# A change to a kernel

A Trainium2 kernel in raw Bass. Each change is traced through the code before it is run; then its result is given, and at the end why.

## The inputs

From the reference program:

~~~python
kernel_name = 'mk_seq_postln_d1_jaxref_r8_83b021'
~~~

The reference program's inputs, by name, type and shape:

~~~text
L0_attn_embeddings: float32 [8, 512, 128]
L0_attn_W_Q: float32 [128, 128]
L0_attn_W_K: float32 [128, 128]
L0_attn_W_V: float32 [128, 128]
L0_ffn_gate_w: float32 [128, 8]
L0_ffn_gate_b: float32 [8]
L0_ffn_w1: float32 [8, 128, 512]
L0_ffn_b1: float32 [8, 512]
L0_ffn_w2: float32 [8, 512, 128]
L0_ffn_b2: float32 [8, 128]
L0_ffn_ln_g: float32 [128]
L0_ffn_ln_b: float32 [128]
~~~

## The kernel

This version passes the check below.

~~~python
from contextlib import ExitStack
import concourse.bass as bass
from concourse import mybir
F32 = mybir.dt.float32
F16 = mybir.dt.float16
BF16 = mybir.dt.bfloat16
I32 = mybir.dt.int32
U32 = mybir.dt.uint32
U8 = mybir.dt.uint8
ALU = mybir.AluOpType
ACT = mybir.ActivationFunctionType
AX = mybir.AxisListType
P = 128
GROUPS = (3, 5)
UNROLL = 8
LAG = 2
TEMPERATURE = 0.9
EPS = 1e-5
WSCALE = 64.0
MASKED = -1e30
RSQRT_MAGIC = float(0x5F3759DF)
def moe_block(nc, emb, W_Q, W_K, W_V, gate_w, gate_b, w1, b1, w2, b2, ln_g, ln_b, out):
    B, S, D = emb.shape
    E, _, F = w1.shape
    TB = S // P
    NT = B * TB
    N = NT * P
    FC = F // P
    TOPK = 2
    SCALE = float(D) ** -0.5
    assert D == P and TB == 4 and sum(GROUPS) == B and E == 8
    group_tiles, group_first, group_b0 = [], [], []
    for g, nb in enumerate(GROUPS):
        need = nb * TB * TOPK + E - 1
        group_first.append(sum(group_tiles))
        group_b0.append(sum(GROUPS[:g]))
        group_tiles.append((need + UNROLL - 1) // UNROLL * UNROLL)
    J = sum(group_tiles)
    PREFILL = J // B
    assert J % B == 0
    ROW = D + 2
    GATE, BACK = D, D + 1
    slots = nc.dram_tensor("slots", [J * P, ROW], F32, kind="Internal").ap()
    returned = nc.dram_tensor("returned", [TOPK * N + J * P, D], F32, kind="Internal").ap()
    ctx = ExitStack()
    with ctx:
        def sb(name, shape, dt=F32):
            return ctx.enter_context(nc.sbuf_tensor(name, shape, dt))
        def sem(name):
            return ctx.enter_context(nc.semaphore(name))
        ident = sb("ident", [P, P])
        ident_h = sb("ident_h", [P, P], F16)
        ident_b = sb("ident_b", [P, P], BF16)
        mask = sb("mask", [P, P], BF16)
        before = sb("before", [P, P], F16)
        ones_h = sb("ones_h", [P, P], F16)
        ones = sb("ones", [P, 64])
        expert_id = sb("expert_id", [P, E])
        wscale = sb("wscale", [P, 1])
        tile_start = sb("tile_start", [1, max(group_tiles)])
        wq, wk, wv = (sb(n, [P, D]) for n in ("wq", "wk", "wv"))
        wqkT = sb("wqkT", [P, 2 * D])
        mqk = sb("mqk", [P, D])
        x_in = sb("x_in", [P, TB, D])
        x_res = sb("x_res", [P, TB, D])
        xT = sb("xT", [P, S])
        gT = sb("gT", [P, S])
        v = sb("v", [P, TB, D])
        OFF = [P * i * (i + 1) // 2 for i in range(TB + 1)]
        probs = sb("probs", [P, OFF[TB]])
        probsT = sb("probsT", [P, OFF[TB]])
        negmax = sb("negmax", [P, NT])
        rowsum = sb("rowsum", [P, NT])
        rinv = sb("rinv", [P, TB])
        z = sb("z", [P, TB, D])
        stats = sb("stats", [P, TB, 6])
        moments = sb("moments", [P, TB, 2])
        rstd = sb("rstd", [P, TB])
        var, square = sb("var", [P, TB]), sb("square", [P, TB])
        xn = sb("xn", [P, TB, D])
        xnT = sb("xnT", [P, S])
        x1 = sb("x1", [P, NT, D])
        gw = sb("gw", [P, E])
        gb = sb("gb", [P, E])
        lng = sb("lng", [P, D])
        lnb = sb("lnb", [P, D])
        logits = sb("logits", [P, TB, E])
        top = sb("top", [P, TB, E])
        topi = sb("topi", [P, TB, E], U32)
        gap = sb("gap", [P, NT])
        egap = sb("egap", [P, NT])
        p1 = sb("p1", [P, NT])
        chosen = sb("chosen", [P, TOPK, NT, E], F16)
        NG = max(GROUPS) * TB * TOPK
        total = sb("total", [P, NG, E])
        running = sb("running", [P, NG, E])
        place = sb("place", [P, NG, E])
        padded_i = sb("padded_i", [P, E], I32)
        padded = sb("padded", [P, E])
        ends = sb("ends", [P, E])
        base = sb("base", [P, E])
        slot_f = sb("slot_f", [P, NG])
        slot_of = sb("slot_of", [P, len(GROUPS), NG], U32)
        HB = 4
        passed = sb("passed", [1, max(group_tiles), E])
        passed_n = sb("passed_n", [1, max(group_tiles)])
        expert_of = sb("expert_of", [1, LAG + J + 2], I32)
        rows = sb("rows", [P, TOPK, NT, ROW])
        W = 2 * F
        wf = sb("wf", [P, W])
        w_halves = sb("w_halves", [P, E * 2 * W], F16)
        BW, LO = F + D, 32
        bias_f = sb("bias_f", [LO + E, BW])
        bias_t = sb("bias_t", [LO + E, BW], F16)
        bias = sb("bias", [P, BW], F16)
        select = sb("select", [P, E * P], F16)
        slot_x = sb("slot_x", [P, HB, D])
        slot_meta = sb("slot_meta", [P, J, 2])
        slot_xT = sb("slot_xT", [P, 2, 2 * P], F16)
        h = sb("h", [P, 2, F])
        hh, hl = sb("hh", [P, HB, F], F16), sb("hl", [P, HB, F], F16)
        y = sb("y", [P, J, ROW])
        ya, yb = x_in, x_res
        stats2 = sb("stats2", [P, TB, 6])
        moments2 = sb("moments2", [P, TB, 2])
        rstd2 = sb("rstd2", [P, TB])
        res = probs[:, 0:2 * S].rearrange("p (i t d) -> p i t d", i=2, t=TB)
        bank = [ctx.enter_context(nc.psum_tensor(f"bank{i}", [P, 512], F32)) for i in range(8)]
        A0, A1, S01, S2, S3, T0, T1, O = bank
        score = [S01[:, 0:P], S01[:, P:3 * P], S2[:, 0:3 * P], S3[:, 0:4 * P]]
        route = T1
        psT, psH, psY = (A0, A1), (S2, S3), (T0, T1)
        const_ready = sem("const_ready")
        ones_ready = sem("ones_ready")
        w_loaded = sem("w_loaded")
        small_loaded = sem("small_loaded")
        x_in_loaded = sem("x_in_loaded")
        x_res_loaded = sem("x_res_loaded")
        ew_loaded = sem("ew_loaded")
        prefilled = sem("prefilled")
        wT_psum, wT_ready = sem("wT_psum"), sem("wT_ready")
        m_psum, m_ready = sem("m_psum"), sem("m_ready")
        xT_psum, xT_ready = sem("xT_psum"), sem("xT_ready")
        g_psum, g_ready = sem("g_psum"), sem("g_ready")
        v_psum, v_ready = sem("v_psum"), sem("v_ready")
        scores_psum, negmax_ready = sem("scores_psum"), sem("negmax_ready")
        probs_ready = sem("probs_ready")
        pT_psum, pT_act, pT_dve = sem("pT_psum"), sem("pT_act"), sem("pT_dve")
        attn_psum, attn_read = sem("attn_psum"), sem("attn_read")
        dve_step = sem("dve_step")
        xn_ready, xnT_psum, xnT_ready = sem("xn_ready"), sem("xnT_psum"), sem("xnT_ready")
        halves_ready, x1_kept = sem("halves_ready"), sem("x1_kept")
        x1b_ready = sem("x1b_ready")
        rows_copied = [sem(f"rows_copied{g}") for g in range(len(GROUPS))]
        logits_psum, logits_read = sem("logits_psum"), sem("logits_read")
        chosen_ready = sem("chosen_ready")
        route_psum, route_read = sem("route_psum"), sem("route_read")
        egap_ready = sem("egap_ready")
        dispatch_ready = sem("dispatch_ready")
        dispatched = [sem(f"dispatched{g}") for g in range(len(GROUPS))]
        ws_ready = sem("ws_ready")
        wh_ready, wl_ready = sem("wh_ready"), sem("wl_ready")
        bias_loaded, bias_ready = sem("bias_loaded"), sem("bias_ready")
        slot_loaded = [sem(f"slot_loaded{s}") for s in range(HB)]
        meta_loaded = sem("meta_loaded")
        wait_held = sem("wait_held")
        slotT_psum, slotT_ready = sem("slotT_psum"), sem("slotT_ready")
        h_psum, gelu_ready, h_split = sem("h_psum"), sem("gelu_ready"), sem("h_split")
        hh_ready = sem("hh_ready")
        y_psum, y_ready = sem("y_psum"), sem("y_ready")
        y_returned = [sem(f"y_returned{g}") for g in range(len(GROUPS))]
        pair_loaded, pair_used = sem("pair_loaded"), sem("pair_used")
        res_ready, stored = sem("res_ready"), [sem(f"stored{i}") for i in range(2)]
        NCONST = 14
        UNITS = 3
        UNIT = [(0, 1), (2,), (3,)]
        block = ctx.enter_context(nc.Block())
        emb_t = emb.rearrange("b (t p) d -> b p t d", p=P)
        out_t = out.rearrange("b (t p) d -> b p t d", p=P)
        def at(x, b, n):
            return bass.ds(b * n, n)
        @block.sync
        def _(sp):
            def batch(x, b):
                return x[b] if isinstance(b, int) else x[bass.ds(b, 1)].rearrange("a p t d -> (a p) t d")
            def copies(b, group):
                tiles = bass.ds(b * TB, TB)
                sp.wait_ge(xn_ready, b + 1)
                sp.dma_start(x1[:, tiles, :], xn[:]).then_inc(x1_kept, 16)
                sp.wait_ge(halves_ready, b + 1)
                sp.dma_start(rows[:, 1, tiles, 0:D], rows[:, 0, tiles, 0:D]).then_inc(rows_copied[group], 16)
            def load_x_in(b):
                sp.wait_ge(xT_psum, b)
                sp.dma_start(x_in[:], batch(emb_t, b)).then_inc(x_in_loaded, 16)
            def load_x_res(b):
                sp.wait_ge(attn_read, b)
                sp.dma_start(x_res[:], batch(emb_t, b)).then_inc(x_res_loaded, 16)
            def beside_step(b, group):
                load_x_in(b + 2)
                copies(b - 1, group)
                load_x_res(b + 1)
            sp.dma_start(x_in[:], emb_t[0]).then_inc(x_in_loaded, 16)
            sp.dma_start(wq[:], W_Q).then_inc(w_loaded, 16)
            sp.dma_start(wk[:], W_K).then_inc(w_loaded, 16)
            sp.dma_start(wv[:], W_V).then_inc(w_loaded, 16)
            sp.dma_start(x_res[:], emb_t[0]).then_inc(x_res_loaded, 16)
            sp.dma_start(gw[:], gate_w).then_inc(small_loaded, 16)
            for row, src, n in ((gb, gate_b, E), (lng, ln_g, D), (lnb, ln_b, D)):
                sp.dma_start(row[:], src.rearrange("(a e) -> a e", a=1).broadcast_to([P, n])).then_inc(small_loaded, 16)
            for r in (0, LO):
                sp.dma_start(bias_f[r:r + E, 0:F], b1).then_inc(bias_loaded, 16)
                sp.dma_start(bias_f[r:r + E, F:BW], b2).then_inc(bias_loaded, 16)
            load_x_in(1)
            load_x_in(2)
            load_x_res(1)
            with sp.Fori(1, GROUPS[0] + 1) as b:
                beside_step(b, 0)
            with sp.Fori(GROUPS[0] + 1, B - 2) as b:
                beside_step(b, 1)
            copies(B - 3, 1)
            load_x_res(B - 1)
            copies(B - 2, 1)
            copies(B - 1, 1)
            for g in range(len(GROUPS)):
                sp.wait_ge(dispatched[g], 16 * TOPK * GROUPS[g] * TB)
                i0, i1 = group_first[g] // UNROLL, (group_first[g] + group_tiles[g]) // UNROLL
                def slot_loads(i, first=False):
                    if not first:
                        sp.wait_ge(meta_loaded, 16 * i)
                    sp.dma_start(slot_meta[:, bass.ds(i * UNROLL, UNROLL), :],
                                 slots[bass.ds(i * (UNROLL * P), UNROLL * P), GATE:ROW]
                                 .rearrange("(j p) w -> p j w", p=P)).then_inc(meta_loaded, 16)
                    first_slot = i * (UNROLL * P) if first else sp.snap(i * (UNROLL * P))
                    for s in range(UNROLL):
                        if not first:
                            sp.wait_ge(slotT_psum, i * UNROLL + (s - HB + 1))
                            sp.sem_inc(wait_held, 1)
                        elif s >= HB:
                            sp.wait_ge(slotT_psum, s - HB + 1)
                        sp.dma_start(slot_x[:, s % HB, :], slots[bass.ds(first_slot + s * P, P), 0:D]).then_inc(slot_loaded[s % HB], 16)
                if i0 == 0:
                    slot_loads(0, first=True)
                    i0 = 1
                with sp.Fori(i0, i1) as i:
                    slot_loads(i)
            for g in range(len(GROUPS)):
                sp.wait_ge(y_returned[g], 16 * group_tiles[g])
                for b in range(group_b0[g], group_b0[g] + GROUPS[g]):
                    if b:
                        sp.wait_ge(pair_used, b)
                    for k, buf in ((0, ya), (1, yb)):
                        r0 = k * N + b * S
                        sp.dma_start(buf[:], returned[r0:r0 + S, :].rearrange("(t p) d -> p t d", p=P)).then_inc(pair_loaded, 16)
            for i in range(2):
                sp.wait_ge(stored[i], 16 * (B // 2))
        @block.tensor
        def _(pe):
            def transpose_x(b):
                pe.wait_ge(x_in_loaded, (b + 1) * 16)
                if not isinstance(b, int) or b:
                    pe.wait_ge(v_ready, b)
                for t in range(TB):
                    m = nc.tensor.transpose(A0[:, t * P:(t + 1) * P], x_in[:, t, :], ident[:])
                m.then_inc(xT_psum, 1)
            def project_g(b):
                pe.wait_ge(xT_ready, b + 1)
                nc.tensor.matmul(A0[:], mqk[:], xT[:], start=True, stop=True).then_inc(g_psum, 1)
            def project_v(b):
                pe.wait_ge(g_ready, b + 1)
                for t in range(TB):
                    m = nc.tensor.matmul(A0[:, t * P:(t + 1) * P], xT[:, t * P:(t + 1) * P], wv[:], start=True, stop=True)
                m.then_inc(v_psum, 1)
            def scores(b):
                pe.wait_ge(g_ready, b + 1)
                if not isinstance(b, int) or b:
                    pe.wait_ge(probs_ready, b * UNITS)
                for u in range(UNITS):
                    for i in UNIT[u]:
                        nc.tensor.matmul(score[i], gT[:, i * P:(i + 1) * P], xT[:, 0:(i + 1) * P], start=True, stop=False)
                        m = nc.tensor.matmul(score[i][:, i * P:(i + 1) * P], ident_b[:], mask[:], start=False, stop=True)
                    m.then_inc(scores_psum, 1)
            def transpose_probs(b, u):
                bk = (T0, T1, T0)[u]
                pe.wait_ge(probs_ready, b * UNITS + (u + 1))
                if u == 2:
                    pe.wait_ge(pT_act, b * 2 + 1)
                elif u == 0:
                    if not isinstance(b, int) or b:
                        pe.wait_ge(pT_act, b * 2)
                elif not isinstance(b, int) or b:
                    pe.wait_ge(pT_dve, b)
                o0 = OFF[UNIT[u][0]]
                for i in UNIT[u]:
                    for j in range(i + 1):
                        o = OFF[i] + j * P
                        m = nc.tensor.transpose(bk[:, o - o0:o - o0 + P], probs[:, o:o + P], ident[:])
                m.then_inc(pT_psum, 1)
            def weigh_values(b, u):
                if u == 1:
                    pe.wait_ge(pT_dve, b + 1)
                else:
                    pe.wait_ge(pT_act, b * 2 + (1 if u == 0 else 2))
                if u == 0:
                    pe.wait_ge(v_ready, b + 1)
                    if not isinstance(b, int) or b:
                        pe.wait_ge(attn_read, b)
                for i in UNIT[u]:
                    for j in range(i + 1):
                        o = OFF[i] + j * P
                        m = nc.tensor.matmul(O[:, i * P:(i + 1) * P], probsT[:, o:o + P], v[:, j, :],
                                             start=(j == 0), stop=(j == i))
                if u == UNITS - 1:
                    m.then_inc(attn_psum, 1)
            def transpose_xn(b):
                pe.wait_ge(xn_ready, b + 1)
                if not isinstance(b, int) or b:
                    pe.wait_ge(logits_read, b)
                for t in range(TB):
                    m = nc.tensor.transpose(A1[:, t * P:(t + 1) * P], xn[:, t, :], ident[:])
                m.then_inc(xnT_psum, 1)
            def gate(b):
                pe.wait_ge(xnT_ready, b + 1)
                for t in range(TB):
                    m = nc.tensor.matmul(A1[:, t * E:(t + 1) * E], xnT[:, t * P:(t + 1) * P], gw[:], start=True, stop=True)
                m.then_inc(logits_psum, 1)
            def step(b, first=False, last=False, routed=False):
                if not last:
                    transpose_x(b + 1)
                transpose_probs(b, 0)
                if routed:
                    pe.wait_ge(route_read, 1)
                transpose_probs(b, 1)
                if not last:
                    project_g(b + 1)
                weigh_values(b, 0)
                transpose_probs(b, 2)
                weigh_values(b, 1)
                if not first:
                    transpose_xn(b - 1)
                weigh_values(b, 2)
                if not first:
                    gate(b - 1)
                if not last:
                    project_v(b + 1)
                    scores(b + 1)
            def prefix_sums(g):
                last_b = group_b0[g] + GROUPS[g]
                pe.wait_ge(chosen_ready, last_b)
                pe.wait_ge(pT_dve, min(last_b + 2, B))
                t0, n = group_b0[g] * TB, GROUPS[g] * TB
                picked = chosen[:, :, t0:t0 + n, :].rearrange("p k t e -> p k (t e)")
                w = TOPK * n * E
                halves = (T1, O)
                if g:
                    pe.wait_ge(attn_read, last_b)
                else:
                    pe.wait_ge(attn_read, last_b + 2)
                nc.tensor.matmul(halves[0][:, 0:w].rearrange("p (k c) -> p k c", k=TOPK), before[:], picked, start=True, stop=True)
                nc.tensor.matmul(halves[1][:, 0:w].rearrange("p (k c) -> p k c", k=TOPK), ones_h[:], picked, start=True, stop=True).then_inc(route_psum, 1)
            pe.wait_ge(const_ready, NCONST)
            pe.wait_ge(w_loaded, 48)
            nc.tensor.transpose(A1[:, 0:P], wq[:], ident[:])
            nc.tensor.transpose(A1[:, P:2 * P], wk[:], ident[:]).then_inc(wT_psum, 1)
            transpose_x(0)
            pe.wait_ge(wT_ready, 1)
            nc.tensor.matmul(A1[:, 2 * P:3 * P], wqkT[:, 0:P], wqkT[:, P:2 * P], start=True, stop=True).then_inc(m_psum, 1)
            pe.wait_ge(m_ready, 1)
            pe.wait_ge(small_loaded, 64)
            project_g(0)
            project_v(0)
            scores(0)
            ROUTE_AT = group_b0[1] + 2
            step(0, first=True)
            with pe.Fori(1, ROUTE_AT) as b:
                step(b)
            prefix_sums(0)
            with pe.Fori(ROUTE_AT, B - 1) as b:
                step(b, routed=True)
            step(B - 1, last=True)
            transpose_xn(B - 1)
            gate(B - 1)
            prefix_sums(1)
            pe.wait_ge(wl_ready, E)
            pe.wait_ge(wh_ready, E)
            pe.wait_ge(bias_ready, 5)
            pe.wait_ge(dispatch_ready, 2)
            pe.wait_ge(logits_read, B)
            def transpose_slots(i, s):
                j = i * UNROLL + s
                pe.wait_ge(slot_loaded[s % HB], i * (UNROLL // HB * 16) + (s // HB + 1) * 16)
                if not isinstance(j, int) or j >= 2:
                    pe.wait_ge(slotT_ready, j - 1)
                src = slot_x[:, s % HB, :].bitcast(F16)
                dst = psT[s % 2][:, 0:P].bitcast(F16)
                for k in range(2):
                    m = nc.tensor.transpose(dst[:, k * P:(k + 1) * P], src[:, k * D:(k + 1) * D], ident_h[:])
                m.then_inc(slotT_psum, 1)
            def of_expert(x, col, n, offset):
                return x[:].bitcast(U8)[:, 2 * col:][:, bass.ds(offset, 2 * n)].bitcast(F16)
            def expand(i, s, e_w, e_s):
                j = i * UNROLL + s
                pe.wait_ge(slotT_ready, j + 1)
                if not isinstance(j, int) or j >= 2:
                    pe.wait_ge(gelu_ready, j - 1)
                xh, xl = slot_xT[:, s % 2, 0:P], slot_xT[:, s % 2, P:2 * P]
                for c in range(FC):
                    o = psH[s % 2][:, c * P:(c + 1) * P]
                    high = of_expert(w_halves, c * P, P, e_w)
                    nc.tensor.matmul(o, high, xh, start=True, stop=False)
                    nc.tensor.matmul(o, high, xl, start=False, stop=False)
                    nc.tensor.matmul(o, of_expert(w_halves, W + c * P, P, e_w), xh, start=False, stop=False)
                    m = nc.tensor.matmul(o, bias[:, c * P:(c + 1) * P], of_expert(select, 0, P, e_s), start=False, stop=True)
                m.then_inc(h_psum, 1)
            def contract(j, s, e_w, e_s):
                pe.wait_ge(h_split, j + 1)
                if not isinstance(j, int) or j >= 2:
                    pe.wait_ge(y_ready, j - 1)
                o = psY[s % 2][:, 0:D]
                for c in range(FC):
                    high = of_expert(w_halves, F + c * D, D, e_w)
                    h_high, h_low = hh[:, s % HB, c * P:(c + 1) * P], hl[:, s % HB, c * P:(c + 1) * P]
                    nc.tensor.matmul(o, h_high, high, start=(c == 0), stop=False)
                    nc.tensor.matmul(o, h_high, of_expert(w_halves, W + F + c * D, D, e_w), start=False, stop=False)
                    nc.tensor.matmul(o, h_low, high, start=False, stop=False)
                nc.tensor.matmul(o, of_expert(select, 0, P, e_s), bias[:, F:BW], start=False, stop=True).then_inc(y_psum, 1)
            def expert_numbers(first, n):
                _, e = nc.values_load_multi_w_load_instructions(expert_of[0:1, bass.ds(first, n)],
                                                                engines=[mybir.EngineType.PE], min_val=0, max_val=E - 1,
                                                                skip_runtime_bounds_check_because="assign() computes 0 .. E - 1")
                return [(pe.snap(x * (4 * W)), pe.snap(x * (2 * P))) for x in e]
            def body(i):
                e = expert_numbers(i * UNROLL, UNROLL + LAG)
                for s in range(UNROLL):
                    transpose_slots(i, s)
                    if not isinstance(i, int) or s >= LAG:
                        contract(i * UNROLL + s - LAG, (s - LAG) % UNROLL, *e[s])
                    expand(i, s, *e[s + LAG])
            body(0)
            with pe.Fori(1, J // UNROLL) as i:
                body(i)
            e = expert_numbers(J, LAG)
            for s in range(LAG):
                contract(J - LAG + s, (J - LAG + s) % UNROLL, *e[s])
        @block.scalar
        def _(act):
            def copy_g(b):
                act.wait_ge(g_psum, b + 1)
                nc.scalar.activation(gT[:], A0[:], ACT.Copy).then_inc(g_ready, 1)
            def copy_v(b):
                act.wait_ge(v_psum, b + 1)
                nc.scalar.activation(v[:].rearrange("p t d -> p (t d)"), A0[:], ACT.Copy).then_inc(v_ready, 1)
            def copy_xnT(b):
                act.wait_ge(xnT_psum, b + 1)
                nc.scalar.activation(xnT[:], A1[:], ACT.Copy).then_inc(xnT_ready, 1)
            def copy_probsT(b, u):
                act.wait_ge(pT_psum, b * UNITS + (u + 1))
                a, n = OFF[UNIT[u][0]], OFF[UNIT[u][-1] + 1] - OFF[UNIT[u][0]]
                nc.scalar.activation(probsT[:, a:a + n], T0[:, 0:n], ACT.Copy).then_inc(pT_act, 1)
            def exponentials(b):
                for u in range(UNITS):
                    act.wait_ge(negmax_ready, b * UNITS + (u + 1))
                    for i in UNIT[u]:
                        col = bass.ds(b * TB + i, 1)
                        m = nc.scalar.activation(probs[:, OFF[i]:OFF[i + 1]], score[i], ACT.Exp,
                                                 bias=negmax[:, col], accum_out=rowsum[:, col])
                    m.then_inc(probs_ready, 1)
            def copy_xT(b):
                act.wait_ge(xT_psum, b + 1)
                nc.scalar.activation(xT[:], A0[:], ACT.Copy).then_inc(xT_ready, 1)
            def load_expert(e):
                if not isinstance(e, int) or e:
                    act.wait_ge(wl_ready, e)
                act.dma_start(wf[:, 0:F], w1[bass.ds(e, 1)].rearrange("a p f -> (a p) f")).then_inc(ew_loaded, 16)
                act.dma_start(wf[:, F:W].rearrange("p (c d) -> p c d", c=FC),
                             w2[bass.ds(e, 1)].rearrange("a (c p) d -> p (a c) d", p=P)).then_inc(ew_loaded, 16)
            def prefill(b):
                act.dma_start(slots[bass.ds(b * (PREFILL * P), PREFILL * P), :].rearrange("(j p) w -> p j w", p=P),
                             y[:, bass.ds(b * PREFILL, PREFILL), :]).then_inc(prefilled, 16)
            def weights_high(e):
                act.wait_ge(ws_ready, e + 1)
                nc.scalar.activation(w_halves[:, bass.ds(e * (2 * W), W)], wf[:], ACT.Copy).then_inc(wh_ready, 1)
            def step(b, first=False, last=False):
                if not last:
                    copy_xT(b + 1)
                copy_probsT(b, 0)
                if not last:
                    copy_g(b + 1)
                if not first:
                    load_expert(b)
                prefill(b)
                copy_probsT(b, 2)
                if not first:
                    copy_xnT(b - 1)
                if not last:
                    copy_v(b + 1)
                    exponentials(b + 1)
                weights_high(b)
            def gate_exp(g):
                t0, n = group_b0[g] * TB, GROUPS[g] * TB
                act.wait_ge(chosen_ready, group_b0[g] + GROUPS[g])
                nc.scalar.activation(egap[:, t0:t0 + n], gap[:, t0:t0 + n], ACT.Exp,
                                     scale=1.0 / TEMPERATURE).then_inc(egap_ready, 1)
            load_expert(0)
            act.wait_ge(const_ready, NCONST)
            act.wait_ge(wT_psum, 1)
            nc.scalar.activation(wqkT[:], A1[:, 0:2 * P], ACT.Copy).then_inc(wT_ready, 1)
            act.wait_ge(m_psum, 1)
            nc.scalar.activation(mqk[:], A1[:, 2 * P:3 * P], ACT.Copy, scale=SCALE).then_inc(m_ready, 1)
            copy_xT(0)
            copy_g(0)
            copy_v(0)
            exponentials(0)
            step(0, first=True)
            ROUTE_AT = group_b0[1] + 2
            with act.Fori(1, ROUTE_AT) as b:
                step(b)
            gate_exp(0)
            with act.Fori(ROUTE_AT, B - 1) as b:
                step(b)
            step(B - 1, last=True)
            copy_xnT(B - 1)
            gate_exp(1)
            def body(i):
                for s in range(UNROLL):
                    j = i * UNROLL + s
                    act.wait_ge(slotT_psum, j + 1)
                    if not isinstance(j, int) or j >= 2:
                        act.wait_ge(h_psum, j - 1)
                    nc.scalar.activation(slot_xT[:, s % 2, :], psT[s % 2][:, 0:P].bitcast(F16), ACT.Copy).then_inc(slotT_ready, 1)
                    act.wait_ge(h_psum, j + 1)
                    if not isinstance(j, int) or j >= 2:
                        act.wait_ge(h_split, j - 1)
                    nc.scalar.activation(h[:, s % 2, :], psH[s % 2][:], ACT.Gelu, scale=1.0 / WSCALE).then_inc(gelu_ready, 1)
            body(0)
            with act.Fori(1, J // UNROLL) as i:
                body(i)
            for b in range(B):
                act.wait_ge(res_ready, b + 1)
                act.dma_start(out_t[b], res[:, b % 2]).then_inc(stored[b % 2], 16)
        @block.vector
        def _(dve):
            chain = [0]
            def link(ins):
                chain[0] += 1
                ins.then_inc(dve_step, 1)
                dve.wait_ge(dve_step, chain[0])
            def maxima(b):
                for u in range(UNITS):
                    dve.wait_ge(scores_psum, b * UNITS + (u + 1))
                    for i in UNIT[u]:
                        m = nc.vector.reduce_max(negmax[:, bass.ds(b * TB + i, 1)], score[i], AX.X, negate=True)
                    m.then_inc(negmax_ready, 1)
            def copy_probsT(b):
                dve.wait_ge(pT_psum, b * UNITS + 2)
                a, n = OFF[2], OFF[3] - OFF[2]
                nc.vector.tensor_copy(probsT[:, a:a + n], T1[:, 0:n]).then_inc(pT_dve, 1)
            def residual(b):
                dve.wait_ge(attn_psum, b + 1)
                nc.vector.reciprocal(rinv[:], rowsum[:, bass.ds(b * TB, TB)])
                dve.drain()
                dve.wait_ge(x_res_loaded, (b + 1) * 16)
                for t in range(TB):
                    m = nc.vector.scalar_tensor_tensor(out=z[:, t, :], in0=O[:, t * P:(t + 1) * P], scalar=rinv[:, t:t + 1],
                                                       in1=x_res[:, t, :], op0=ALU.mult, op1=ALU.add)
                m.then_inc(attn_read, 1)
            def rsqrt_step(i, r, variance, tmp):
                v = nc.vector
                if i == 0:
                    v.tensor_scalar(r.bitcast(I32), variance.bitcast(I32), -0.5, RSQRT_MAGIC, ALU.mult, ALU.add)
                elif i in (1, 5):
                    v.tensor_tensor(tmp, r, r, ALU.mult)
                elif i == 2:
                    v.tensor_tensor(tmp, tmp, variance, ALU.mult)
                elif i == 3:
                    v.scalar_tensor_tensor(out=tmp, in0=tmp, scalar=-10.0 / 3.0, in1=tmp, op0=ALU.add, op1=ALU.mult)
                elif i == 4:
                    v.scalar_tensor_tensor(out=r, in0=tmp, scalar=5.0, in1=r, op0=ALU.add, op1=ALU.mult)
                elif i == 6:
                    v.scalar_tensor_tensor(out=tmp, in0=tmp, scalar=-0.5 * 0.375 ** 3, in1=variance, op0=ALU.mult, op1=ALU.mult)
                else:
                    v.scalar_tensor_tensor(out=r, in0=tmp, scalar=1.5 * 0.375, in1=r, op0=ALU.add, op1=ALU.mult)
            def norm_and_choose(b, norm=True, choose=True):
                v = nc.vector
                c = b - 1
                tiles, ctiles = (bass.ds(x * TB, TB) for x in (b, c))
                if norm:
                    dve.wait_ge(attn_read, b + 1)
                    for t in range(TB):
                        v.bn_stats(stats[:, t, :], z[:, t, :])
                if choose:
                    dve.wait_ge(logits_psum, b)
                    v.tensor_tensor(logits[:], A1[:, 0:TB * E].rearrange("p (t e) -> p t e", t=TB),
                                    gb[:].rearrange("p (a e) -> p a e", a=1).broadcast_to([P, TB, E]), ALU.add).then_inc(logits_read, 1)
                dve.drain()
                if norm:
                    for t in range(TB):
                        v.bn_aggr(moments[:, t, :], stats[:, t, :])
                if choose:
                    for t in range(TB):
                        v.max(top[:, t, :], logits[:, t, :])
                dve.drain()
                if norm:
                    v.tensor_scalar(var[:].rearrange("p (t a) -> p t a", a=1), moments[:, :, 1:2], EPS, None, ALU.add)
                if choose:
                    for t in range(TB):
                        v.max_index(topi[:, t, :], top[:, t, :], logits[:, t, :])
                    v.tensor_tensor(gap[:, ctiles].rearrange("p (t a) -> p t a", a=1), top[:, :, 1:2], top[:, :, 0:1], ALU.subtract)
                dve.drain()
                if norm:
                    rsqrt_step(0, rstd[:], var[:], square[:])
                if choose:
                    for k in range(TOPK):
                        m = v.tensor_tensor(chosen[:, k, ctiles, :],
                                            expert_id[:].rearrange("p (a e) -> p a e", a=1).broadcast_to([P, TB, E]),
                                            topi[:, :, k:k + 1].broadcast_to([P, TB, E]), ALU.is_equal)
                    m.then_inc(chosen_ready, 1)
                if norm:
                    for i in range(1, 8):
                        dve.drain()
                        rsqrt_step(i, rstd[:], var[:], square[:])
                    dve.drain()
                    if not isinstance(b, int) or b:
                        dve.wait_ge(xnT_psum, b)
                        dve.wait_ge(x1_kept, b * 16)
                    for t in range(TB):
                        m = v.tensor_scalar(xn[:, t, :], z[:, t, :], moments[:, t, 0:1], rstd[:, t:t + 1],
                                            ALU.subtract, ALU.mult)
                    m.then_inc(xn_ready, 1)
                    dve.drain()
                    halves = rows[:].bitcast(F16)
                    v.tensor_copy(halves[:, 0, tiles, 0:D], xn[:])
                    dve.drain()
                    v.tensor_tensor(halves[:, 0, tiles, D:2 * D], xn[:], halves[:, 0, tiles, 0:D], ALU.subtract).then_inc(halves_ready, 1)
            def step(b, first=False, last=False):
                copy_probsT(b)
                residual(b)
                if not last:
                    maxima(b + 1)
                norm_and_choose(b, choose=not first)
            def split_biases():
                dve.wait_ge(bias_loaded, 64)
                v, low = nc.vector, slice(LO, LO + E)
                v.tensor_scalar(bias_f[low, :], bias_f[low, :], WSCALE, None, ALU.mult).then_inc(bias_ready, 1)
                v.tensor_scalar(bias[0:E, :], bias_f[0:E, :], WSCALE, None, ALU.mult).then_inc(bias_ready, 1)
                dve.wait_ge(bias_ready, 2)
                v.tensor_copy(bias_t[low, :], bias_f[low, :]).then_inc(bias_ready, 1)
                dve.wait_ge(bias_ready, 3)
                v.tensor_tensor(bias[low, :], bias_f[low, :], bias_t[low, :], ALU.subtract).then_inc(bias_ready, 2)
            def assign(g):
                t0, n = group_b0[g] * TB, GROUPS[g] * TB
                m, w = TOPK * n, TOPK * n * E
                dve.wait_ge(route_psum, g + 1)
                pre, tot = T1[:, 0:w], O[:, 0:w]
                flat = lambda x: x[:, 0:m, :].rearrange("p m e -> p (m e)")
                nc.vector.tensor_copy(flat(place), pre)
                link(nc.vector.tensor_copy(flat(total), tot))
                nc.vector.memset(rinv[0:1, 0:1], 0.0).then_inc(route_read, 1)
                for e in range(E):
                    ins = nc.vector.tensor_tensor_scan(running[:, 0:m, e], ones[:, 0:m], total[:, 0:m, e], 0.0,
                                                       ALU.mult, ALU.add)
                link(ins)
                link(nc.vector.tensor_scalar(padded_i[:], running[:, m - 1, :], float(P - 1), None, ALU.add))
                link(nc.vector.tensor_scalar(padded_i[:], padded_i[:], -P, None, ALU.bitwise_and))
                link(nc.vector.tensor_copy(padded[:], padded_i[:]))
                link(nc.vector.tensor_tensor_scan(ends[:], ones[:, 0:E], padded[:], 0.0, ALU.mult, ALU.add))
                link(nc.vector.tensor_tensor(base[:], ends[:], padded[:], ALU.subtract))
                link(nc.vector.tensor_tensor(flat(place), flat(place), flat(running), ALU.add))
                link(nc.vector.tensor_tensor(flat(place), flat(place), flat(total), ALU.subtract))
                link(nc.vector.tensor_tensor(place[:, 0:m, :], place[:, 0:m, :],
                                             base[:].rearrange("p (a e) -> p a e", a=1).broadcast_to([P, m, E]), ALU.add))
                for k in range(TOPK):
                    ins = nc.vector.tensor_tensor(place[:, k * n:(k + 1) * n, :], place[:, k * n:(k + 1) * n, :],
                                                  chosen[:, k, t0:t0 + n, :], ALU.mult)
                link(ins)
                link(nc.vector.tensor_reduce(slot_f[:, 0:m], place[:, 0:m, :], AX.X, ALU.add))
                link(nc.vector.tensor_scalar(slot_of[:, g, 0:m], slot_f[:, 0:m], float(group_first[g] * P), None, ALU.add))
                nt = group_tiles[g]
                link(nc.vector.tensor_tensor(passed[:, 0:nt, :],
                                             tile_start[:, 0:nt].rearrange("p (t a) -> p t a", a=1).broadcast_to([1, nt, E]),
                                             ends[0:1, :].rearrange("p (a e) -> p a e", a=1).broadcast_to([1, nt, E]), ALU.is_ge))
                link(nc.vector.tensor_reduce(passed_n[:, 0:nt], passed[:, 0:nt, :], AX.X, ALU.add))
                j0 = LAG + group_first[g]
                link(nc.vector.tensor_scalar(expert_of[:, j0:j0 + nt], passed_n[:, 0:nt], float(E - 1), None, ALU.min))
                dve.wait_ge(egap_ready, g + 1)
                link(nc.vector.tensor_scalar(p1[:, t0:t0 + n], egap[:, t0:t0 + n], WSCALE, WSCALE, ALU.mult, ALU.add))
                link(nc.vector.reciprocal(p1[:, t0:t0 + n], p1[:, t0:t0 + n]))
                col = lambda k: rows[:, k, t0:t0 + n, GATE]
                nc.vector.tensor_copy(col(0), p1[:, t0:t0 + n])
                link(nc.vector.tensor_tensor(col(1), p1[:, t0:t0 + n], egap[:, t0:t0 + n], ALU.mult))
                nc.vector.memset(rinv[0:1, 0:1], 0.0).then_inc(dispatch_ready, 1)
            nc.vector.memset(ones[:], 1.0).then_inc(ones_ready, 1)
            dve.wait_ge(ones_ready, 1)
            dve.wait_ge(small_loaded, 64)
            dve.wait_ge(const_ready, NCONST)
            maxima(0)
            ROUTE_AT = group_b0[1] + 2
            split_biases()
            step(0, first=True)
            with dve.Fori(1, ROUTE_AT) as b:
                step(b)
            assign(0)
            with dve.Fori(ROUTE_AT, B - 1) as b:
                step(b)
            step(B - 1, last=True)
            norm_and_choose(B, norm=False)
            assign(1)
            def split(i, s):
                j = i * UNROLL + s
                dve.wait_ge(gelu_ready, j + 1)
                nc.vector.tensor_copy(hh[:, s % HB, :], h[:, s % 2, :]).then_inc(hh_ready, 1)
                dve.wait_ge(hh_ready, j + 1)
                nc.vector.tensor_tensor(hl[:, s % HB, :], h[:, s % 2, :], hh[:, s % HB, :], ALU.subtract).then_inc(h_split, 1)
            def weigh(j, s):
                dve.wait_ge(y_psum, j + 1)
                nc.vector.tensor_scalar(y[:, bass.ds(j, 1), 0:D].rearrange("p a d -> p (a d)"), psY[s % 2][:, 0:D],
                                        slot_meta[:, bass.ds(j, 1), 0:1].rearrange("p a d -> p (a d)"), None, ALU.mult).then_inc(y_ready, 1)
            def body(i):
                dve.wait_ge(meta_loaded, (i + 1) * 16)
                for s in range(UNROLL):
                    if not isinstance(i, int) or s >= LAG:
                        weigh(i * UNROLL + s - LAG, (s - LAG) % UNROLL)
                    split(i, s)
            body(0)
            with dve.Fori(1, J // UNROLL) as i:
                body(i)
            for s in range(LAG):
                weigh(J - LAG + s, (J - LAG + s) % UNROLL)
            def norm_stats(src, st, mo, rs):
                for t in range(TB):
                    m = nc.vector.bn_stats(st[:, t, :], src[:, t, :])
                dve.drain()
                for t in range(TB):
                    m = nc.vector.bn_aggr(mo[:, t, :], st[:, t, :])
                dve.drain()
                nc.vector.tensor_scalar(var[:].rearrange("p (t a) -> p t a", a=1), mo[:, :, 1:2], EPS, None, ALU.add)
                for i in range(8):
                    dve.drain()
                    rsqrt_step(i, rs[:], var[:], square[:])
                dve.drain()
            for b in range(B):
                if b:
                    dve.wait_ge(res_ready, b)
                dve.wait_ge(pair_loaded, 32 * (b + 1))
                link(nc.vector.tensor_tensor(z[:], ya[:], yb[:], ALU.add))
                norm_stats(z, stats, moments, rstd)
                for t in range(TB):
                    ins = nc.vector.tensor_scalar(z[:, t, :], z[:, t, :], moments[:, t, 0:1], rstd[:, t:t + 1],
                                                  ALU.subtract, ALU.mult)
                link(ins)
                link(nc.vector.tensor_tensor(z[:], z[:], lng[:].rearrange("p (a d) -> p a d", a=1).broadcast_to([P, TB, D]), ALU.mult))
                if b == 0:
                    dve.wait_ge(x1b_ready, 1)
                nc.vector.tensor_tensor(z[:], z[:], x1[:, b * TB:(b + 1) * TB, :], ALU.add).then_inc(pair_used, 1)
                dve.wait_ge(pair_used, b + 1)
                norm_stats(z, stats2, moments2, rstd2)
                if b >= 2:
                    dve.wait_ge(stored[b % 2], 16 * (b // 2))
                for t in range(TB):
                    ins = nc.vector.tensor_scalar(res[:, b % 2, t, :], z[:, t, :], moments2[:, t, 0:1], rstd2[:, t:t + 1],
                                                  ALU.subtract, ALU.mult)
                ins.then_inc(res_ready, 1)
        @block.gpsimd
        def _(pool):
            made = sem("made")
            g = nc.gpsimd
            g.memset(ident[:], 0.0).then_inc(made, 1)
            g.memset(wscale[:], WSCALE).then_inc(const_ready, 1)
            g.memset(mask[:], 0.0).then_inc(made, 1)
            g.memset(before[:], 1.0).then_inc(made, 1)
            g.memset(ones_h[:], 1.0).then_inc(const_ready, 1)
            pool.wait_ge(made, 3)
            g.affine_select(out=ident[:], in_=ident[:], compare_op=ALU.not_equal, fill=1.0, base=0,
                            pattern=[[-1, P]], channel_multiplier=1).then_inc(const_ready, 1)
            g.affine_select(out=mask[:], in_=mask[:], compare_op=ALU.is_ge, fill=MASKED, base=0,
                            pattern=[[-1, P]], channel_multiplier=1).then_inc(const_ready, 1)
            g.affine_select(out=before[:], in_=before[:], compare_op=ALU.is_gt, fill=0.0, base=0,
                            pattern=[[1, P]], channel_multiplier=-1).then_inc(const_ready, 1)
            pool.wait_ge(const_ready, 5)
            g.tensor_copy(ident_h[:], ident[:]).then_inc(const_ready, 1)
            g.tensor_copy(ident_b[:], ident[:]).then_inc(const_ready, 1)
            g.iota(expert_id[:], [[1, E]], base=0, channel_multiplier=0, allow_small_or_imprecise_dtypes=True).then_inc(const_ready, 1)
            g.iota(tile_start[:], [[P, max(group_tiles)]], base=0, channel_multiplier=0,
                   allow_small_or_imprecise_dtypes=True).then_inc(const_ready, 1)
            g.iota(rows[:, :, :, BACK].bitcast(I32), [[N, TOPK], [P, NT]], base=0, channel_multiplier=1).then_inc(const_ready, 1)
            g.memset(y[:], 0.0).then_inc(made, 1)
            pool.wait_ge(made, 4)
            g.iota(y[:, :, BACK].bitcast(I32), [[P, J]], base=TOPK * N, channel_multiplier=1).then_inc(const_ready, 1)
            g.memset(expert_of[:], 0).then_inc(const_ready, 1)
            g.memset(bias[:], 0.0).then_inc(const_ready, 1)
            by_expert = select[:].rearrange("p (e m) -> p e m", e=E)
            g.memset(select[:], 0.0).then_inc(made, 1)
            pool.wait_ge(made, 5)
            g.affine_select(out=by_expert, in_=by_expert, compare_op=ALU.not_equal, fill=1.0, base=0,
                            pattern=[[-1, E], [0, P]], channel_multiplier=1).then_inc(made, 1)
            pool.wait_ge(made, 6)
            g.affine_select(out=by_expert, in_=by_expert, compare_op=ALU.not_equal, fill=1.0, base=-LO,
                            pattern=[[-1, E], [0, P]], channel_multiplier=1).then_inc(const_ready, 1)
            def split_weights(e):
                pool.wait_ge(ew_loaded, e * 32 + 32)
                g.tensor_tensor(wf[:], wf[:], wscale[:].broadcast_to([P, W]), ALU.mult).then_inc(ws_ready, 1)
                pool.wait_ge(wh_ready, e + 1)
                g.tensor_tensor(w_halves[:, bass.ds(e * (2 * W) + W, W)], wf[:], w_halves[:, bass.ds(e * (2 * W), W)],
                                ALU.subtract).then_inc(wl_ready, 1)
            def dispatch(gr, t0, t1):
                n = GROUPS[gr] * TB
                for t in range(t0, t1):
                    for k in range(TOPK):
                        c = k * n + t
                        g.indirect_dma_start(slots, bass.IndirectOffsetOnAxis(ap=slot_of[:, gr, c:c + 1], axis=0),
                                             rows[:, k, group_b0[gr] * TB + t, :], None).then_inc(dispatched[gr], 16)
            split_first = group_b0[1] + 2
            with pool.Fori(0, split_first) as e:
                split_weights(e)
            parts = E - split_first
            for i in range(parts):
                split_weights(split_first + i)
                if i == 0:
                    pool.wait_ge(dispatch_ready, 1)
                    pool.wait_ge(prefilled, 16 * -(-group_tiles[0] // PREFILL))
                    pool.wait_ge(rows_copied[0], 16 * GROUPS[0])
                n = GROUPS[0] * TB
                dispatch(0, n * i // parts, n * (i + 1) // parts)
            pool.wait_ge(dispatch_ready, 2)
            pool.wait_ge(prefilled, 16 * B)
            pool.wait_ge(rows_copied[1], 16 * GROUPS[1])
            dispatch(1, 0, GROUPS[1] * TB)
            pool.wait_ge(x1_kept, 16 * B)
            for b in range(B):
                tiles = slice(b * TB, (b + 1) * TB)
                ins = g.tensor_tensor(x1[:, tiles, :], x1[:, tiles, :], lnb[:].rearrange("p (a d) -> p a d", a=1).broadcast_to([P, TB, D]),
                                      ALU.add)
            ins.then_inc(x1b_ready, 1)
            for gr in range(len(GROUPS)):
                for j in range(group_first[gr], group_first[gr] + group_tiles[gr]):
                    pool.wait_ge(y_ready, j + 1)
                    g.indirect_dma_start(returned, bass.IndirectOffsetOnAxis(ap=slot_meta[:, j, 1:2].bitcast(U32), axis=0),
                                         y[:, j, 0:D], None).then_inc(y_returned[gr], 16)
_INS = ["L0_attn_embeddings", "L0_attn_W_Q", "L0_attn_W_K", "L0_attn_W_V", "L0_ffn_gate_w", "L0_ffn_gate_b",
        "L0_ffn_w1", "L0_ffn_b1", "L0_ffn_w2", "L0_ffn_b2", "L0_ffn_ln_g", "L0_ffn_ln_b"]
def kernel(**inputs):
    import numpy as _np
    import concourse.bacc as _bacc
    from concourse import mybir as _mybir
    from concourse.bass_utils import run_bass_kernel_spmd as _run
    nc = _bacc.Bacc("TRN2", target_bir_lowering=False, num_devices=1)
    arrays, args = {}, []
    for name in _INS:
        a = _np.ascontiguousarray(inputs[name])
        arrays[f"in_{name}_dram"] = a
        args.append(nc.dram_tensor(f"in_{name}_dram", a.shape, _mybir.dt.from_np(a.dtype), kind="ExternalInput").ap())
    shape = arrays["in_L0_attn_embeddings_dram"].shape
    args.append(nc.dram_tensor("out_0_dram", shape, _mybir.dt.float32, kind="ExternalOutput").ap())
    moe_block(nc, *args)
    r = _run(nc, [arrays], core_ids=[0])
    return r.results[0]["out_0_dram"]
~~~

## The check

Each version is built for the chip and then run in the instruction-level simulator with its race detector on. The run must end, and the outputs must be finite and agree with the reference within bounds. A version can fail by a data race, a semaphore race, a deadlock, NaN or inf, wrong values, a read of memory that it has not written, or a refusal by the build. The simulator fills memory that was never written with NaN and refuses most reads of bytes that still belong to an earlier tile.

## Change 1, to the kernel above

~~~diff
--- before.py
+++ after.py
@@ -428,16 +428,21 @@
                                                                 engines=[mybir.EngineType.PE], min_val=0, max_val=E - 1,
                                                                 skip_runtime_bounds_check_because="assign() computes 0 .. E - 1")
                 return [(pe.snap(x * (4 * W)), pe.snap(x * (2 * P))) for x in e]
-            def body(i):
+            def body(i, last=False):
                 e = expert_numbers(i * UNROLL, UNROLL + LAG)
                 for s in range(UNROLL):
-                    transpose_slots(i, s)
+                    if s < UNROLL - 1:
+                        transpose_slots(i, s + 1)
+                    elif not last:
+                        transpose_slots(i + 1, 0)
                     if not isinstance(i, int) or s >= LAG:
                         contract(i * UNROLL + s - LAG, (s - LAG) % UNROLL, *e[s])
                     expand(i, s, *e[s + LAG])
+            transpose_slots(0, 0)
             body(0)
-            with pe.Fori(1, J // UNROLL) as i:
+            with pe.Fori(1, J // UNROLL - 1) as i:
                 body(i)
+            body(J // UNROLL - 1, last=True)
             e = expert_numbers(J, LAG)
             for s in range(LAG):
                 contract(J - LAG + s, (J - LAG + s) % UNROLL, *e[s])
@@ -520,20 +525,26 @@
             step(B - 1, last=True)
             copy_xnT(B - 1)
             gate_exp(1)
-            def body(i):
+            def copy_slots(j, s):
+                act.wait_ge(slotT_psum, j + 1)
+                if not isinstance(j, int) or j >= 2:
+                    act.wait_ge(h_psum, j - 1)
+                nc.scalar.activation(slot_xT[:, s % 2, :], psT[s % 2][:, 0:P].bitcast(F16), ACT.Copy).then_inc(slotT_ready, 1)
+            def gelu(j, s):
+                act.wait_ge(h_psum, j + 1)
+                if not isinstance(j, int) or j >= 2:
+                    act.wait_ge(h_split, j - 1)
+                nc.scalar.activation(h[:, s % 2, :], psH[s % 2][:], ACT.Gelu, scale=1.0 / WSCALE).then_inc(gelu_ready, 1)
+            def body(i, last=False):
                 for s in range(UNROLL):
-                    j = i * UNROLL + s
-                    act.wait_ge(slotT_psum, j + 1)
-                    if not isinstance(j, int) or j >= 2:
-                        act.wait_ge(h_psum, j - 1)
-                    nc.scalar.activation(slot_xT[:, s % 2, :], psT[s % 2][:, 0:P].bitcast(F16), ACT.Copy).then_inc(slotT_ready, 1)
-                    act.wait_ge(h_psum, j + 1)
-                    if not isinstance(j, int) or j >= 2:
-                        act.wait_ge(h_split, j - 1)
-                    nc.scalar.activation(h[:, s % 2, :], psH[s % 2][:], ACT.Gelu, scale=1.0 / WSCALE).then_inc(gelu_ready, 1)
+                    if s < UNROLL - 1 or not last:
+                        copy_slots(i * UNROLL + (s + 1), s + 1)
+                    gelu(i * UNROLL + s, s)
+            copy_slots(0, 0)
             body(0)
-            with act.Fori(1, J // UNROLL) as i:
+            with act.Fori(1, J // UNROLL - 1) as i:
                 body(i)
+            body(J // UNROLL - 1, last=True)
             for b in range(B):
                 act.wait_ge(res_ready, b + 1)
                 act.dma_start(out_t[b], res[:, b % 2]).then_inc(stored[b % 2], 16)
~~~

### Trace

1. Hunks in order.
   - PE `body(i, last=False)`: `transpose_slots` runs one slot ahead. It touches psT (A0, A1), slot_x, `slot_loaded[..]`, `slotT_ready` and `slotT_psum`.
   - PE loop: `transpose_slots(0, 0)` before `body(0)`, Fori now 1 .. J//UNROLL-1, then `body(J // UNROLL - 1, last=True)` with a Python int. The tail contracts are unchanged.
   - ACT: the body is split into `copy_slots` and `gelu`, with the copy one slot ahead. It touches slot_xT, h, `slotT_ready` and `gelu_ready`.
   - ACT loop: `copy_slots(0, 0)`, body(0), Fori to J//UNROLL-1, then the last body with an int.
   - The DVE, SP and Pool streams are untouched.

2. Sizes. GROUPS = (3, 5), TB = 4, TOPK = 2, E = 8. Group 0 needs 24+7 = 31, rounded to 32. Group 1 needs 40+7 = 47, rounded to 48. So J = 80 and J // UNROLL = 10. PE now runs i = 0 (int), i = 1..8 (register) and i = 9 (int). DVE still runs body(0), Fori 1..9 and two tail weighs.

3. Transposes ahead: is psT overwritten too early? T(j+1) writes psT[(j+1)%2], last read by copy(j-1). `pe.wait_ge(slotT_ready, j - 1)` evaluated for j+1 demands slotT_ready >= j, which is copy(j-1) complete. T(0) and T(1) skip that wait. A0's previous reader, copy_v(B-1), is covered by the `v_ready` wait in `weigh_values`. A1's last reader, the logits add, is covered by `pe.wait_ge(logits_read, B)`. The banks are safe.

4. The crossing `transpose_slots(i + 1, 0)`: for i = 0 it gives j = 8, slot_loaded[0] >= 1*32+16 = 48, the third load on that semaphore (slots 0, 4, 8). For i = 8 it gives j = 72 and 8*32+32+16 = 304 = 19*16, and slot 72 is the 19th load there. SP's load of slot j waits for slotT_psum >= j-3, so load 72 needs only T(68). One load per semaphore is in flight.

5. Does copy(j+1) overwrite slot_xT while expand(j-1) reads it? `act.wait_ge(h_psum, j - 1)` for j+1 demands h_psum >= j, so expand(j-1) is complete. gelu(j) keeps its h_psum >= j+1 and h_split >= j-1 waits, so h and psH are protected as before.

6. Does the new order form a cycle in the steady state? PE at slot j issues T(j+1), C(j-2), E(j). ACT issues copy(j+1), gelu(j).
   - T(j+1) needs copy(j-1).
   - C(j-2) needs split(j-2), hence gelu(j-2).
   - E(j) needs copy(j) and gelu(j-2).
   - copy(j+1) needs T(j+1) and E(j-1), both in front of E(j) on PE.

   First trips: T0, T1, E0, T2, E1, T3, C0, E2 against copy0, copy1, gelu0, copy2, gelu1. Each finds its predecessor, so there is no cycle here. At the group boundary, T(32) waits for group 1's dispatch, which Pool issues without waiting for any y_ready; that progresses too.

7. The last trip on PE. The unchanged condition is `if not isinstance(i, int) or s >= LAG:` before `contract(i * UNROLL + s - LAG, ...)`. It was meant for body(0), where slots -2 and -1 do not exist. Now i = 9 is also an int, so at s = 0 and s = 1 the condition is false. Contracts due there are 72+0-2 = 70 and 72+1-2 = 71. Does anything else issue them? Body 8 (register) covers 62..69. Body 9 at s = 2..7 covers 72..77. The tail covers `J - LAG + s` = 78, 79. Contracts 70 and 71 are issued nowhere.

8. Consequence by counts. After body 8, y_psum ends at 70 (contracts 0..69). DVE in its i = 8 trip does weigh(69), split(71), leaving h_split = 72. In trip i = 9, s = 0, it runs weigh(70): `dve.wait_ge(y_psum, j + 1)` demands 71. Only `contract` increments y_psum, and the next one PE has is contract(72).

9. PE in body 9: T(73), E(72) needs slotT_ready 73 and gelu_ready 71, available. T(74), E(73) needs gelu_ready 72, available. T(75), then contract(72): `pe.wait_ge(h_split, j + 1)` demands 73. split(72) sits on DVE behind weigh(70), so h_split stays 72. The wait on y_ready >= 71 would also fail, since y_ready is at 70. PE waits for DVE and DVE waits for PE.

10. ACT: gelu(72) needs h_split 71 and gelu(73) needs 72; both pass. copy(75) passes. gelu(74) needs h_psum 75, but E(74) is behind contract(72), so ACT stops too. Pool stops at y_ready >= 71 and SP at y_returned[1]. No timing lets anything free them.

11. Remaining places. The ACT last body carries no LAG guard, so all of copies 0..79 and gelus 0..79 are listed, with copy 80 omitted by `last`. `expert_numbers(72, 10)` reads expert_of[72:82] of 84 columns, in bounds. No new operand kind appears. In-order issue on PE, ACT and DVE means the missing contracts cannot be skipped over.

12. Ranking. No unordered access was found before slot 70, and wrong values cannot be reached because the run never ends. The certain fault is the int-typed last body dropping contracts 70 and 71, leaving DVE at y_psum >= 71 and PE at h_split >= 73. The forecast is a deadlock.

Verdict before the run: it deadlocks (chance of passing: 2 in 100).

### Result

The version deadlocked.

~~~text
DeadlockException: Deadlock detected!
simulate(): machine quiescent with 5 timeline(s) still parked — deadlock:
  Core 0: DVE waits for PE, PE waits for DVE.
  The program has branches, so an instruction said to be still to come may never run.
  Core 0: DVE is stuck at I-5299 (FusedRegOps, just before kernel.py:726): y_psum (Sem161) is 70 and must be >= 71. PE I-2196 (Matmult, kernel.py:425) would add 1, but comes 22 instructions after I-2165, where PE is stuck; 7 more instructions would add to it.
  Core 0: PE is stuck at I-2165 (EventSemaphore, just before kernel.py:422): h_split (Sem159) is 72 and must be >= 73. DVE I-3802 (TensorTensor, kernel.py:723) adds 1 on each pass of its loop, and DVE is stuck in that loop at I-5299; 7 more instructions would add to it.
  Core 0: SP is stuck at I-420 (DMACopy, kernel.py:253): pair_used (Sem166) is 0 and must be >= 1. DVE I-3988 (TensorTensor, kernel.py:764) would add 1, but comes 80 instructions after I-5299, where DVE is stuck; 7 more instructions would add to it.
  Core 0: ACT is stuck at I-3109 (EventSemaphore, just before kernel.py:537): h_psum (Sem157) is 74 and must be >= 75. PE I-2236 (Matmult, kernel.py:412) would add 1, but comes 48 instructions after I-2165, where PE is stuck; 5 more instructions would add to it.
  Core 0: PL is stuck at I-5104 (RegisterMove, just before kernel.py:847): y_ready (Sem162) is 70 and must be >= 71. DVE I-3790 (TensorScalarPtr, kernel.py:726) adds 1 on each pass of its loop, and DVE is stuck in that loop at I-5299; 9 more instructions would add to it.
~~~

## Trying a fix

Step 7 found it: int `i` = 9 fails the guard, so contracts 70 and 71 are never issued. Hence y_psum 70 against 71 on DVE, and h_split 72 against 73 on PE. The guard must skip slots only when `i` is 0; no other printed guard has the slip.

~~~diff
--- before.py
+++ after.py
@@ -436,5 +436,5 @@
                     elif not last:
                         transpose_slots(i + 1, 0)
-                    if not isinstance(i, int) or s >= LAG:
+                    if not isinstance(i, int) or i or s >= LAG:
                         contract(i * UNROLL + s - LAG, (s - LAG) % UNROLL, *e[s])
                     expand(i, s, *e[s + LAG])
~~~

Body 9 now issues contracts 70 to 77 and the tail 78 and 79, so y_psum reaches 80 and every weigh has its count. The expert columns 72 and 73 match slots 70 and 71. Body 0 still skips its first two. The remaining risk is a fault in the output phase, which the deadlock kept from running; its lines are unchanged, and the buffer waits for psT, slot_xT, h and hh recount correctly, so that risk is small. Chance of passing: 93 in 100.

The patched version passed the check.

The run confirms the count: with contracts 70 and 71 issued, all queues finish, the output phase included, and no race or wrong value shows. It is the simulator's result; the patched version was not run on a chip. The patch cures the fault and adds no wait beyond those that the two restored contracts carry. It gives up nothing of the change: the one-slot lookahead and the peeled last trips stay.

## Why change 1 failed

The deciding rule comes from the code: only `contract` increments `y_psum`, once per slot, and `weigh` waits for that count in slot order. In the original kernel `body(0)` was PE's only call with an int, so "int" and "first trip" meant the same. A chip would hang too; the Trainium skill's page on debugging hangs lists an unsatisfiable set of semaphore waits as a cause (not run).

The trace in hindsight. Step 7 decided it, and steps 8 and 9 give exactly the reported counts on DVE and PE.

Step 10 is false in "SP at y_returned[1]". `y_returned[0]` is satisfied by the 32 tiles of group 0, SP loads batch 0, and it then stops in batch 1 at `sp.wait_ge(pair_used, b)`, since DVE never reaches the output phase. What step 10 says of ACT and Pool holds.

The patched version keeps the one-slot lookahead and passes, which bears out steps 3 to 6 in the simulator. No second fault showed.

To carry over. When any trip but the first is peeled from a loop into a call with a Python int, check every `isinstance(i, int)` guard in the body that stands for "first trip", and count that each slot is still issued once against the consumer's waits.
